# Causal, routed and relative-bias attention stages over one normalised residual stream

A Trainium2 kernel in Tile, and a series of changes to it. Each change is traced through the code, then its result is given.

The residual stream of 8 batches stays in the SBUF tile `xs`, and four stages update it in turn: causal attention, routed attention over the 256 top-ranked tokens of a batch, attention with a relative bias, and routed attention again. Before each stage, `bn_stats` and `inv_std` give every token of each 128-token chunk a mean and an inverse deviation, which `normed` applies on the Vector engine. TensorE does the transposes, projections and scores into PSUM; the Scalar engine takes the exponentials, and the two engines share the copies out of PSUM. Each stage is software-pipelined: the row maxima or the projections of a later group are issued ahead, and the value matmuls of a group are drained one to three steps late. Pools with one to four buffers per tag hold the tiles, and dependencies recorded per tile order the engines and the DMAs.

## The inputs

The reference program's inputs, by name, type and shape:

~~~text
L0_attn_a_x: float32 [8, 512, 256]
L0_attn_a_Wq: float32 [256, 256]
L0_attn_a_Wk: float32 [256, 256]
L0_attn_a_Wv: float32 [256, 256]
L0_attn_a_Wo: float32 [256, 256]
L0_attn_b_w_qkv: float32 [3072, 256]
L0_attn_b_w_out: float32 [256, 1024]
L0_attn_b_rel_bias: float32 [511, 16]
L0_ffn_Wg: float32 [256, 1]
L0_ffn_Wq: float32 [256, 256]
L0_ffn_Wk: float32 [256, 256]
L0_ffn_Wv: float32 [256, 256]
L0_ffn_Wo: float32 [256, 256]
~~~

## The kernel

This version passes the check below.

~~~python
from contextlib import ExitStack
import concourse.bass as bass
import concourse.tile as tile
from concourse import mybir
from concourse.masks import make_identity
from concourse._compat import with_exitstack
FP = mybir.dt.float32
BF = mybir.dt.bfloat16
AF = mybir.ActivationFunctionType
ALU = mybir.AluOpType
AX = mybir.AxisListType
PSUM = bass.MemoryType.PSUM
DRAM = bass.MemoryType.DRAM
P = 128
B, N, D = 8, 512, 256
H = 16
DH = 16
HG = 4
NG = H // HG
BAND = 32
VW = DH + 1
NC = N // P
NT = B * NC
KC = D // P
CAP = N // 2
CC = CAP // P
BD = 64
NP = H // 2
NREL = 511
TW = P * (NC - 1) + N
EPS = 1e-5
NEG = -1e30
@with_exitstack
def kernel_body(
    ctx: ExitStack,
    tc: tile.TileContext,
    x: bass.AP,
    a_qkv: bass.AP,
    a_o: bass.AP,
    rope_c: bass.AP,
    rope_s: bass.AP,
    f_g: bass.AP,
    f_q: bass.AP,
    f_k: bass.AP,
    f_v: bass.AP,
    f_o: bass.AP,
    b_qkv: bass.AP,
    b_o: bass.AP,
    b_rel: bass.AP,
    out: bass.AP,
):
    nc = tc.nc
    const = ctx.enter_context(tc.tile_pool(name="const", bufs=1))
    small = ctx.enter_context(tc.tile_pool(name="small", bufs=4))
    dram = ctx.enter_context(tc.tile_pool(name="dram", bufs=1, space=DRAM))
    xs = const.tile([P, NT, D], FP, name="xs")
    for b in range(B):
        eng = nc.sync if b % 2 == 0 else nc.scalar
        eng.dma_start(
            out=xs[:, b * NC : (b + 1) * NC, :],
            in_=x[b].rearrange("(c p) d -> p c d", p=P),
        )
    ident = const.tile([P, P], FP, name="ident")
    make_identity(nc, ident)
    def chunk_stats(mv, ti):
        st = small.tile([P, nc.vector.BN_STATS_DIM], FP, name="st")
        nc.vector.bn_stats(st, xs[:, ti, :])
        nc.vector.bn_aggr(mv[:, ti, :], st)
    def new_stats():
        return small.tile([P, NT, 2], FP, name="mv", bufs=2)
    def inv_std(mv):
        ve = small.tile([P, NT], FP, name="ve", bufs=2)
        nc.vector.tensor_scalar(ve, mv[:, :, 1], EPS, None, ALU.add)
        sd = small.tile([P, NT], FP, name="sd", bufs=2)
        nc.scalar.activation(sd, ve, AF.Sqrt)
        r0 = small.tile([P, NT], FP, name="r0", bufs=2)
        nc.vector.reciprocal(r0, sd)
        t = small.tile([P, NT], FP, name="tn", bufs=2)
        nc.vector.tensor_tensor(t, r0, r0, ALU.mult)
        nc.vector.tensor_tensor(t, t, ve, ALU.mult)
        nc.vector.tensor_scalar(t, t, -0.5, 1.5, ALU.mult, ALU.add)
        r1 = small.tile([P, NT], FP, name="r1", bufs=2)
        nc.vector.tensor_tensor(r1, r0, t, ALU.mult)
        return r1
    def normed(dst, ti, mv, rs):
        nc.vector.tensor_scalar(
            dst, xs[:, ti, :], mv[:, ti, 0:1], rs[:, ti : ti + 1], ALU.subtract, ALU.mult
        )
    def add_residual(ti, psum, mv):
        nc.vector.tensor_tensor(xs[:, ti, :], xs[:, ti, :], psum, ALU.add)
        if mv is not None:
            chunk_stats(mv, ti)
    turn = [0]
    def evacuate(dst, src):
        turn[0] += 1
        if turn[0] % 2:
            nc.scalar.copy(dst, src)
        else:
            nc.vector.tensor_copy(dst, src)
    def causal_stage(mv, mv_next):
        with ExitStack() as es:
            cst = es.enter_context(tc.tile_pool(name="a_const", bufs=1))
            p2 = es.enter_context(tc.tile_pool(name="a_2", bufs=2))
            p3 = es.enter_context(tc.tile_pool(name="a_3", bufs=3))
            ps_sc = es.enter_context(tc.tile_pool(name="a_sc", bufs=2, space=PSUM))
            ps_mm = es.enter_context(tc.tile_pool(name="a_mm", bufs=2, space=PSUM))
            ps_av = es.enter_context(tc.tile_pool(name="a_av", bufs=2, space=PSUM))
            wqkv = cst.tile([P, KC, 3 * D], FP, name="wqkv")
            nc.gpsimd.dma_start(out=wqkv, in_=a_qkv.rearrange("(k p) o -> p k o", p=P))
            rc = cst.tile([P, NC, 2, DH], FP, name="rc")
            nc.sync.dma_start(out=rc, in_=rope_c.rearrange("(c p) w d -> p c w d", p=P))
            rs_ = cst.tile([P, NC, 2, DH], FP, name="rs_")
            nc.sync.dma_start(out=rs_, in_=rope_s.rearrange("(c p) w d -> p c w d", p=P))
            wo = cst.tile([P, KC, D], FP, name="wo")
            nc.gpsimd.dma_start(out=wo, in_=a_o.rearrange("(k p) o -> p k o", p=P))
            identb = cst.tile([P, P], BF, name="identb")
            nc.vector.tensor_copy(identb, ident)
            mask_q = cst.tile([P, P], BF, name="mask_q")
            nc.gpsimd.memset(mask_q, 0.0)
            nc.gpsimd.affine_select(
                out=mask_q, in_=mask_q, compare_op=ALU.is_ge, fill=NEG,
                base=0, pattern=[[-1, P]], channel_multiplier=1,
            )
            mask_k = cst.tile([P, P], BF, name="mask_k")
            nc.gpsimd.memset(mask_k, 0.0)
            nc.gpsimd.affine_select(
                out=mask_k, in_=mask_k, compare_op=ALU.is_ge, fill=NEG,
                base=0, pattern=[[1, P]], channel_multiplier=-1,
            )
            pads = []
            for i in range(3):
                t = cst.tile([P, 2, H, BAND], FP, name=f"pad{i}")
                nc.gpsimd.memset(t, 0.0)
                nc.gpsimd.memset(t[:, 1, :, DH : DH + 1], 1.0)
                pads.append(t)
            mpads = []
            for i in range(3):
                t = cst.tile([P, NC, HG, BAND], FP, name=f"mpad{i}")
                nc.gpsimd.memset(t, 0.0)
                mpads.append(t)
            vaugs = []
            for i in range(2):
                t = cst.tile([P, NC, H, VW], FP, name=f"vaug{i}")
                nc.gpsimd.memset(t[:, :, :, DH:VW], 1.0)
                vaugs.append(t)
            rs = inv_std(mv)
            off = [0]
            for j in range(1, NC):
                off.append(off[-1] + N - P * (j - 1))
            PTW = off[-1] + P
            def project(b):
                qkT = p2.tile([P, 2 * NG, N], FP, name="qkT")
                vaug = vaugs[b % 2]
                for c in range(NC):
                    ti = b * NC + c
                    xn = p2.tile([P, D], FP, name="xn")
                    normed(xn, ti, mv, rs)
                    tp = ps_mm.tile([P, N], FP, name="mm")
                    for k in range(KC):
                        nc.tensor.transpose(tp[:, k * P : (k + 1) * P], xn[:, k * P : (k + 1) * P], ident)
                    xnT = p2.tile([P, KC, P], FP, name="xnT")
                    evacuate(xnT.rearrange("p k t -> p (k t)"), tp[:, : KC * P])
                    qk = ps_mm.tile([P, N], FP, name="mm")
                    for k in range(KC):
                        nc.tensor.matmul(qk, xnT[:, k, :], wqkv[:, k, : 2 * D], start=k == 0, stop=k == KC - 1)
                    vp = ps_mm.tile([P, N], FP, name="mm")
                    for k in range(KC):
                        nc.tensor.matmul(
                            vp[:, :D], xnT[:, k, :], wqkv[:, k, 2 * D :], start=k == 0, stop=k == KC - 1
                        )
                    nc.scalar.copy(vaug[:, c, :, 0:DH], vp[:, :D].rearrange("p (h d) -> p h d", d=DH))
                    qs = p2.tile([P, 2 * D], FP, name="qs")
                    nc.scalar.copy(qs, qk)
                    t1 = p2.tile([P, 2 * D], FP, name="t1")
                    nc.vector.tensor_tensor(
                        t1.rearrange("p (w h d) -> p w h d", w=2, d=DH),
                        qk.rearrange("p (w h d) -> p w h d", w=2, d=DH),
                        rc[:, c].unsqueeze(2).to_broadcast([P, 2, H, DH]),
                        ALU.mult,
                    )
                    t2 = p2.tile([P, 2 * D], FP, name="t2")
                    qv = qs.rearrange("p (w h i e) -> p w h i e", w=2, h=H, e=2)
                    tv = t2.rearrange("p (w h i e) -> p w h i e", w=2, h=H, e=2)
                    sv = rs_[:, c].rearrange("p w (i e) -> p w i e", e=2)
                    for e in range(2):
                        nc.gpsimd.tensor_tensor(
                            tv[:, :, :, :, e],
                            qv[:, :, :, :, 1 - e],
                            sv[:, :, :, e].unsqueeze(2).to_broadcast([P, 2, H, DH // 2]),
                            ALU.mult,
                        )
                    pad = pads[ti % 3]
                    nc.vector.tensor_tensor(
                        pad.rearrange("p w h d -> p (w h) d")[:, :, 0:DH],
                        t1.rearrange("p (w d) -> p w d", d=DH),
                        t2.rearrange("p (w d) -> p w d", d=DH),
                        ALU.add,
                    )
                    pt = ps_sc.tile([P, 2, N], FP, name="sc")
                    pf = pad.rearrange("p w (g h) d -> p (w g) (h d)", g=NG)
                    for m in range(2 * NG):
                        nc.tensor.transpose(
                            pt[:, m // NG, (m % NG) * P : (m % NG + 1) * P], pf[:, m, :], ident
                        )
                    for w in range(2):
                        evacuate(
                            qkT[:, w * NG : (w + 1) * NG, c * P : (c + 1) * P],
                            pt[:, w, :].rearrange("p (g t) -> p g t", g=NG),
                        )
                return qkT, vaug
            count = [0]
            def row_max(qkT, g):
                mp = mpads[count[0] % 3]
                count[0] += 1
                for a in range(NC):
                    nk = (a + 1) * P
                    for pr in range(HG // 2):
                        sc = ps_sc.tile([P, 2, N], FP, name="sc")
                        for j in range(2):
                            r = BAND * (2 * pr + j)
                            nc.tensor.matmul(
                                sc[:, j, :nk],
                                qkT[r : r + BAND, g, a * P : (a + 1) * P],
                                qkT[r : r + BAND, NG + g, :nk],
                                start=True, stop=False,
                            )
                        for j in range(2):
                            nc.tensor.matmul(sc[:, j, nk - P : nk], identb, mask_q, start=False, stop=True)
                        nc.vector.tensor_reduce(
                            mp[:, a, 2 * pr : 2 * pr + 2, DH], sc[:, :, :nk], AX.X, ALU.max
                        )
                mt = ps_mm.tile([P, N], FP, name="mm")
                for a in range(NC):
                    nc.tensor.transpose(
                        mt[:, a * P : (a + 1) * P], mp[:, a].rearrange("p h d -> p (h d)"), ident
                    )
                qa = p2.tile([P, N], FP, name="qa")
                nc.vector.tensor_tensor(qa, qkT[:, g, :], mt, ALU.subtract)
                return qa
            def weights(qkT, qa, g, pr):
                pT = p2.tile([P, 2, PTW], FP, name="pT")
                for j in range(NC):
                    nq = N - j * P
                    sc = ps_sc.tile([P, 2, N], FP, name="sc")
                    for h in range(2):
                        r = BAND * (2 * pr + h)
                        nc.tensor.matmul(
                            sc[:, h, :nq],
                            qkT[r : r + BAND, NG + g, j * P : (j + 1) * P],
                            qa[r : r + BAND, j * P :],
                            start=True, stop=False,
                        )
                    for h in range(2):
                        nc.tensor.matmul(sc[:, h, :P], identb, mask_k, start=False, stop=True)
                    nc.scalar.activation(pT[:, :, off[j] : off[j] + nq], sc[:, :, :nq], AF.Exp)
                return pT
            def values(pT, vaug, av, g, pr):
                for h in range(2):
                    hh = 2 * pr + h
                    for a in range(NC):
                        for j in range(a + 1):
                            o = off[j] + (a - j) * P
                            nc.tensor.matmul(
                                av[:, a, hh, :], pT[:, h, o : o + P], vaug[:, j, g * HG + hh, :],
                                start=j == 0, stop=j == a,
                            )
            def divide(av, on, g):
                ri = small.tile([P, NC, HG], FP, name="ri")
                nc.vector.reciprocal(ri, av[:, :, :, DH])
                nc.vector.tensor_tensor(
                    on[:, :, g * HG * DH : (g + 1) * HG * DH].rearrange("p a (h d) -> p a h d", d=DH),
                    av[:, :, :, 0:DH],
                    ri.unsqueeze(3).to_broadcast([P, NC, HG, DH]),
                    ALU.mult,
                )
            def finish(b, on):
                for a in range(NC):
                    tp = ps_mm.tile([P, N], FP, name="mm")
                    for k in range(KC):
                        nc.tensor.transpose(
                            tp[:, k * P : (k + 1) * P], on[:, a, k * P : (k + 1) * P], ident
                        )
                    oT = p2.tile([P, KC, P], FP, name="oT")
                    evacuate(oT.rearrange("p k t -> p (k t)"), tp[:, : KC * P])
                    yp = ps_mm.tile([P, N], FP, name="mm")
                    for k in range(KC):
                        nc.tensor.matmul(yp[:, :D], oT[:, k, :], wo[:, k, :], start=k == 0, stop=k == KC - 1)
                    add_residual(b * NC + a, yp[:, :D], mv_next)
            groups = [(b, g) for b in range(B) for g in range(NG)]
            state = {0: project(0)}
            ahead = row_max(state[0][0], 0)
            late = None
            def drain(late):
                pT, vaug, av, on, b, g, pr = late
                values(pT, vaug, av, g, pr)
                if pr == HG // 2 - 1:
                    divide(av, on, g)
                    if g == NG - 1:
                        finish(b, on)
            on = None
            for n, (b, g) in enumerate(groups):
                qkT, vaug = state[b]
                qa = ahead
                if g == 0:
                    on = p2.tile([P, NC, D], FP, name="on")
                if g == NG // 2 and b + 1 < B:
                    state[b + 1] = project(b + 1)
                if n + 1 < len(groups):
                    b1, g1 = groups[n + 1]
                    ahead = row_max(state[b1][0], g1)
                avt = ps_av.tile([P, N], FP, name="av")
                av = avt[:, : NC * HG * VW].rearrange("p (a h d) -> p a h d", a=NC, h=HG)
                for pr in range(HG // 2):
                    pT = weights(qkT, qa, g, pr)
                    if late is not None:
                        drain(late)
                    late = (pT, vaug, av, on, b, g, pr)
            drain(late)
    fw = {}
    def load_routed():
        cst = const
        fw["q"] = cst.tile([P, KC, NG, P], FP, name="fwq")
        nc.gpsimd.dma_start(out=fw["q"], in_=f_q.rearrange("(k p) (g o) -> p k g o", p=P, g=NG))
        fw["k"] = cst.tile([P, KC, NG, P], FP, name="fwk")
        nc.gpsimd.dma_start(out=fw["k"], in_=f_k.rearrange("(k p) (g o) -> p k g o", p=P, g=NG))
        fw["v"] = cst.tile([P, KC, D], FP, name="fwv")
        nc.gpsimd.dma_start(out=fw["v"], in_=f_v.rearrange("(k p) o -> p k o", p=P))
        fw["o"] = cst.tile([P, KC, D], FP, name="fwo")
        nc.gpsimd.dma_start(out=fw["o"], in_=f_o.rearrange("(k p) o -> p k o", p=P))
        fw["g"] = cst.tile([P, D], FP, name="fwg")
        nc.gpsimd.dma_start(out=fw["g"], in_=f_g.rearrange("d o -> o d").partition_broadcast(P))
        fw["before"] = cst.tile([P, TW], FP, name="before")
        nc.gpsimd.memset(fw["before"], 1.0)
        nc.gpsimd.affine_select(
            out=fw["before"], in_=fw["before"], compare_op=ALU.is_gt, fill=0.0,
            base=P * (NC - 1), pattern=[[-1, TW]], channel_multiplier=1,
        )
        fw["row"] = cst.tile([P, CAP], FP, name="iota_row")
        nc.gpsimd.iota(
            fw["row"], pattern=[[1, CAP]], base=0, channel_multiplier=0,
            allow_small_or_imprecise_dtypes=True,
        )
        fw["col"] = cst.tile([P, CC], FP, name="iota_col")
        nc.gpsimd.iota(
            fw["col"], pattern=[[P, CC]], base=0, channel_multiplier=1,
            allow_small_or_imprecise_dtypes=True,
        )
        fw["ones"] = cst.tile([P, 1], FP, name="band_one")
        tmp = cst.tile([P, HG], FP, name="band_tmp")
        nc.vector.tensor_copy(
            tmp, ident.rearrange("p (g d) -> p g d", d=BAND)[:, :, DH]
        )
        nc.vector.tensor_reduce(fw["ones"], tmp, AX.X, ALU.add)
    def routed_stage(mv, mv_next):
        with ExitStack() as es:
            cst = es.enter_context(tc.tile_pool(name="f_const", bufs=1))
            p1 = es.enter_context(tc.tile_pool(name="f_1", bufs=1))
            p2 = es.enter_context(tc.tile_pool(name="f_2", bufs=2))
            ps_sc = es.enter_context(tc.tile_pool(name="f_sc", bufs=2, space=PSUM))
            ps_mm = es.enter_context(tc.tile_pool(name="f_mm", bufs=2, space=PSUM))
            ps_av = es.enter_context(tc.tile_pool(name="f_av", bufs=2, space=PSUM))
            mpads = []
            for i in range(3):
                t = cst.tile([P, CC, HG, BAND], FP, name=f"fmpad{i}")
                nc.gpsimd.memset(t, 0.0)
                mpads.append(t)
            vaugs = []
            for i in range(2):
                t = cst.tile([P, CC, H, VW], FP, name=f"fvaug{i}")
                nc.gpsimd.memset(t[:, :, :, DH:VW], 1.0)
                vaugs.append(t)
            rs = inv_std(mv)
            def spread(src):
                tp = ps_mm.tile([P, N], FP, name="mm")
                for c in range(NC):
                    nc.tensor.transpose(
                        tp[:, c * P : (c + 1) * P], src[:, c : c + 1].to_broadcast([P, P]), ident
                    )
                return tp
            def route(b):
                xn = p1.tile([P, NC, D], FP, name="xn")
                z = small.tile([P, NC], FP, name="z", bufs=2)
                junk = p1.tile([P, N], FP, name="junk")
                for c in range(NC):
                    normed(xn[:, c, :], b * NC + c, mv, rs)
                    nc.vector.tensor_tensor_reduce(
                        out=junk[:, :D], in0=xn[:, c, :], in1=fw["g"], scale=1.0, scalar=0.0,
                        op0=ALU.mult, op1=ALU.add, accum_out=z[:, c : c + 1],
                    )
                gate = small.tile([P, NC], FP, name="gate", bufs=2)
                nc.scalar.activation(gate, z, AF.Exp, scale=-1.0)
                nc.vector.tensor_scalar(gate, gate, 1.0, None, ALU.add)
                nc.vector.reciprocal(gate, gate)
                zb = spread(z)
                ra = small.tile([P, NC], FP, name="ra", bufs=2)
                rb = small.tile([P, NC], FP, name="rb", bufs=2)
                for c in range(NC):
                    u = P * (NC - 1 - c)
                    nc.vector.tensor_scalar(
                        junk, zb, z[:, c : c + 1], None, ALU.is_gt, ALU.add, accum_out=ra[:, c : c + 1]
                    )
                    nc.vector.scalar_tensor_tensor(
                        out=junk, in0=zb, scalar=z[:, c : c + 1], in1=fw["before"][:, u : u + N],
                        op0=ALU.is_equal, op1=ALU.mult, accum_out=rb[:, c : c + 1],
                    )
                rank = small.tile([P, NC], FP, name="rank", bufs=2)
                nc.vector.tensor_tensor(rank, ra, rb, ALU.add)
                pick = p1.tile([P, NC, CAP], FP, name="pick")
                for c in range(NC):
                    nc.vector.tensor_scalar(pick[:, c, :], fw["row"], rank[:, c : c + 1], None, ALU.is_equal)
                rr = spread(rank)
                put = p2.tile([P, CC, N], FP, name="put")
                for cc in range(CC):
                    nc.vector.tensor_scalar(put[:, cc, :], rr, fw["col"][:, cc : cc + 1], None, ALU.is_equal)
                xp = ps_mm.tile([P, N], FP, name="mm")
                for k in range(KC):
                    for c in range(NC):
                        nc.tensor.matmul(
                            xp[:, k * CAP : (k + 1) * CAP], xn[:, c, k * P : (k + 1) * P], pick[:, c, :],
                            start=c == 0, stop=c == NC - 1,
                        )
                xsel = p1.tile([P, KC, CAP], FP, name="xsel")
                evacuate(xsel.rearrange("p k t -> p (k t)"), xp)
                qT = p2.tile([P, NG, CAP], FP, name="qT")
                kT = p2.tile([P, NG, CAP], FP, name="kT")
                for w, dst in (("q", qT), ("k", kT)):
                    for g0 in range(0, NG, 2):
                        pp = ps_mm.tile([P, N], FP, name="mm")
                        for gi in range(2):
                            for k in range(KC):
                                nc.tensor.matmul(
                                    pp[:, gi * CAP : (gi + 1) * CAP], fw[w][:, k, g0 + gi, :], xsel[:, k, :],
                                    start=k == 0, stop=k == KC - 1,
                                )
                        d = dst[:, g0 : g0 + 2, :].rearrange("p g t -> p (g t)")
                        if w == "q":
                            nc.vector.tensor_scalar(d, pp, DH**-0.5, None, ALU.mult)
                        else:
                            nc.scalar.activation(d, pp, AF.Identity, bias=fw["ones"])
                vaug = vaugs[b % 2]
                vp = ps_mm.tile([P, N], FP, name="mm")
                for cc in range(CC):
                    for k in range(KC):
                        nc.tensor.matmul(
                            vp[:, cc * D : (cc + 1) * D], xsel[:, k, cc * P : (cc + 1) * P], fw["v"][:, k, :],
                            start=k == 0, stop=k == KC - 1,
                        )
                evacuate(
                    vaug.rearrange("p c h d -> p (c h) d")[:, :, 0:DH],
                    vp.rearrange("p (c d) -> p c d", d=DH),
                )
                return qT, kT, vaug, put, gate
            count = [0]
            def row_max(qT, kT, g):
                mp = mpads[count[0] % 3]
                count[0] += 1
                for pr in range(HG // 2):
                    sct = ps_sc.tile([P, 2, N], FP, name="sc")
                    sc = sct.rearrange("p h (a t) -> p h a t", a=CC)
                    for a in range(CC):
                        for h in range(2):
                            r = BAND * (2 * pr + h)
                            nc.tensor.matmul(
                                sc[:, h, a, :],
                                qT[r : r + BAND, g, a * P : (a + 1) * P],
                                kT[r : r + BAND, g, :],
                                start=True, stop=True,
                            )
                    nc.vector.tensor_reduce(
                        mp[:, :, 2 * pr : 2 * pr + 2, DH].rearrange("p a h -> p h a"), sc, AX.X, ALU.max
                    )
                mt = ps_mm.tile([P, N], FP, name="mm")
                for a in range(CC):
                    nc.tensor.transpose(
                        mt[:, a * P : (a + 1) * P], mp[:, a].rearrange("p h d -> p (h d)"), ident
                    )
                qa = p2.tile([P, CAP], FP, name="qa")
                nc.vector.tensor_tensor(qa, qT[:, g, :], mt[:, :CAP], ALU.subtract)
                return qa
            def weights(kT, qa, g, pr):
                pT = p2.tile([P, 2, CC, CAP], FP, name="pT")
                sct = ps_sc.tile([P, 2, N], FP, name="sc")
                sc = sct.rearrange("p h (a t) -> p h a t", a=CC)
                for j in range(CC):
                    for h in range(2):
                        r = BAND * (2 * pr + h)
                        nc.tensor.matmul(
                            sc[:, h, j, :],
                            kT[r : r + BAND, g, j * P : (j + 1) * P],
                            qa[r : r + BAND, :],
                            start=True, stop=True,
                        )
                nc.scalar.activation(
                    pT.rearrange("p h a t -> p (h a t)"), sct.rearrange("p h t -> p (h t)"), AF.Exp
                )
                return pT
            def drain(late):
                pT, s, av, on, b, g, pr = late
                for h in range(2):
                    hh = 2 * pr + h
                    for a in range(CC):
                        for j in range(CC):
                            nc.tensor.matmul(
                                av[:, a, hh, :], pT[:, h, j, a * P : (a + 1) * P], s[2][:, j, g * HG + hh, :],
                                start=j == 0, stop=j == CC - 1,
                            )
                if pr == HG // 2 - 1:
                    ri = small.tile([P, CC, HG], FP, name="fri")
                    nc.vector.reciprocal(ri, av[:, :, :, DH])
                    nc.vector.tensor_tensor(
                        on[:, :, g * HG * DH : (g + 1) * HG * DH].rearrange("p a (h d) -> p a h d", d=DH),
                        av[:, :, :, 0:DH],
                        ri.unsqueeze(3).to_broadcast([P, CC, HG, DH]),
                        ALU.mult,
                    )
                    if g == NG - 1:
                        finish(b, on, s[3], s[4])
            def finish(b, on, put, gate):
                oT = p1.tile([P, KC, N], FP, name="oT")
                for k in range(KC):
                    sp = ps_mm.tile([P, N], FP, name="mm")
                    for cc in range(CC):
                        nc.tensor.matmul(
                            sp, on[:, cc, k * P : (k + 1) * P], put[:, cc, :],
                            start=cc == 0, stop=cc == CC - 1,
                        )
                    evacuate(oT[:, k, :], sp)
                for c in range(NC):
                    ti = b * NC + c
                    yp = ps_mm.tile([P, N], FP, name="mm")
                    for k in range(KC):
                        nc.tensor.matmul(
                            yp[:, :D], oT[:, k, c * P : (c + 1) * P], fw["o"][:, k, :],
                            start=k == 0, stop=k == KC - 1,
                        )
                    nc.vector.scalar_tensor_tensor(
                        out=xs[:, ti, :], in0=yp[:, :D], scalar=gate[:, c : c + 1], in1=xs[:, ti, :],
                        op0=ALU.mult, op1=ALU.add,
                    )
                    if mv_next is not None:
                        chunk_stats(mv_next, ti)
                if mv_next is None:
                    nc.sync.dma_start(
                        out=out[b].rearrange("(c p) d -> p c d", p=P),
                        in_=xs[:, b * NC : (b + 1) * NC, :],
                    )
            groups = [(b, g) for b in range(B) for g in range(NG)]
            state = {0: route(0)}
            ahead = row_max(state[0][0], state[0][1], 0)
            late = None
            on = None
            for n, (b, g) in enumerate(groups):
                s = state[b]
                qa = ahead
                if g == 0:
                    on = p1.tile([P, CC, D], FP, name="on")
                if g == NG // 2 and b + 1 < B:
                    state[b + 1] = route(b + 1)
                if n + 1 < len(groups):
                    b1, g1 = groups[n + 1]
                    ahead = row_max(state[b1][0], state[b1][1], g1)
                avt = ps_av.tile([P, N], FP, name="av")
                av = avt[:, : CC * HG * VW].rearrange("p (a h d) -> p a h d", a=CC, h=HG)
                for pr in range(HG // 2):
                    pT = weights(s[1], qa, g, pr)
                    if late is not None:
                        drain(late)
                    late = (pT, s, av, on, b, g, pr)
            drain(late)
    bw = {}
    def load_biased(pool):
        bw["qkv"] = pool.tile([P, KC, 3, H * BD], FP, name="bwqkv")
        for w in (2, 0, 1):
            nc.gpsimd.dma_start(
                out=bw["qkv"][:, :, w, :],
                in_=b_qkv.rearrange("(k p) (w o) -> p k w o", p=P, w=3)[:, :, w, :],
            )
        bw["o"] = pool.tile([P, NP, D], FP, name="bwo")
        nc.gpsimd.dma_start(out=bw["o"], in_=b_o.rearrange("(k p) o -> p k o", p=P))
        ext = pool.tile([H, 2 * N], FP, name="ext")
        nc.sync.dma_start(out=ext[:, :NREL], in_=b_rel)
        nc.vector.tensor_copy(
            ext[:, NREL:], ext[:, NREL - 1 : NREL].to_broadcast([H, 2 * N - NREL])
        )
        dext = dram.tile([H, 2 * N], FP, name="dext")
        nc.sync.dma_start(out=dext, in_=ext)
        rows = dram.tile([H, P, 2 * N], FP, name="rows")
        bw["bias"] = pool.tile([P, H, TW], FP, name="bias")
        for h in range(H):
            eng = nc.sync if h % 2 == 0 else nc.scalar
            eng.dma_start(out=rows[h], in_=dext[h].partition_broadcast(P))
            row = rows[h]
            src = bass.AP(row.tensor, row.offset + P - 1, [[2 * N - 1, P], [1, TW]])
            eng.dma_start(out=bw["bias"][:, h, :], in_=src)
    def biased_stage(mv, mv_next):
        with ExitStack() as es:
            p1 = es.enter_context(tc.tile_pool(name="b_1", bufs=1))
            p2 = es.enter_context(tc.tile_pool(name="b_2", bufs=2))
            p3 = es.enter_context(tc.tile_pool(name="b_3", bufs=3))
            ps_s = es.enter_context(tc.tile_pool(name="b_s", bufs=2, space=PSUM))
            ps_t = es.enter_context(tc.tile_pool(name="b_t", bufs=2, space=PSUM))
            ps_mm = es.enter_context(tc.tile_pool(name="b_mm", bufs=2, space=PSUM))
            ps_av = es.enter_context(tc.tile_pool(name="b_av", bufs=2, space=PSUM))
            rs = inv_std(mv)
            HALF = NP // 2
            HW = HALF * 2 * BD
            def transposed(b):
                xnT = p2.tile([P, KC, N], FP, name="xnT")
                for c in range(NC):
                    xn = p2.tile([P, D], FP, name="xn")
                    normed(xn, b * NC + c, mv, rs)
                    tp = ps_mm.tile([P, N], FP, name="mm")
                    for k in range(KC):
                        nc.tensor.transpose(tp[:, k * P : (k + 1) * P], xn[:, k * P : (k + 1) * P], ident)
                    evacuate(
                        xnT[:, :, c * P : (c + 1) * P],
                        tp[:, : KC * P].rearrange("p (k t) -> p k t", k=KC),
                    )
                return xnT
            def value_half(xnT, half):
                v = p2.tile([P, NC, HW], FP, name="v")
                for c in range(NC):
                    vp = ps_mm.tile([P, N], FP, name="mm")
                    for k in range(KC):
                        nc.tensor.matmul(
                            vp, xnT[:, k, c * P : (c + 1) * P],
                            bw["qkv"][:, k, 2, half * HW : (half + 1) * HW],
                            start=k == 0, stop=k == KC - 1,
                        )
                    evacuate(v[:, c, :], vp)
                return v
            def queries_keys(xnT, hp):
                got = []
                for w in range(2):
                    pp = ps_mm.tile([P, N], FP, name="mm")
                    for k in range(KC):
                        nc.tensor.matmul(
                            pp, bw["qkv"][:, k, w, hp * P : (hp + 1) * P], xnT[:, k, :],
                            start=k == 0, stop=k == KC - 1,
                        )
                    t = p2.tile([P, N], FP, name="qT" if w == 0 else "kT")
                    if w == 0:
                        nc.scalar.mul(t, pp, BD**-0.5)
                    else:
                        nc.vector.tensor_copy(t, pp)
                    got.append(t)
                return got
            def unit_weights(u):
                qT, kT = u["qk"]
                r, a, h = u["j"] * BD, u["a"], u["h"]
                sp = ps_s.tile([P, N], FP, name="s")
                nc.tensor.matmul(
                    sp, qT[r : r + BD, a * P : (a + 1) * P], kT[r : r + BD, :], start=True, stop=True
                )
                s = p3.tile([P, N], FP, name="s", bufs=4)
                nm = small.tile([P, 1], FP, name="nm")
                m0 = P * (NC - 1 - a)
                nc.vector.tensor_tensor_reduce(
                    out=s, in0=sp, in1=bw["bias"][:, h, m0 : m0 + N], scale=-1.0, scalar=3.0e38,
                    op0=ALU.add, op1=ALU.min, accum_out=nm,
                )
                nc.scalar.activation(
                    s, s, AF.Exp, bias=nm, scale=-1.0, accum_out=u["sums"][:, a, u["j"] : u["j"] + 1]
                )
                u["s"] = s
            def unit_turn(u):
                tp = ps_t.tile([P, N], FP, name="t")
                for kc in range(NC):
                    nc.tensor.transpose(tp[:, kc * P : (kc + 1) * P], u["s"][:, kc * P : (kc + 1) * P], ident)
                u["pT"] = p3.tile([P, N], FP, name="pT")
                evacuate(u["pT"], tp)
            def unit_values(u):
                hv = (u["h"] % (2 * HALF)) * BD
                for kc in range(NC):
                    nc.tensor.matmul(
                        u["av"][:, u["a"], u["j"], :], u["pT"][:, kc * P : (kc + 1) * P],
                        u["v"][:, kc, hv : hv + BD],
                        start=kc == 0, stop=kc == NC - 1,
                    )
                if u["last"]:
                    end_pair(u)
            def end_pair(u):
                ri = small.tile([P, NC, 2], FP, name="bri")
                nc.vector.reciprocal(ri, u["sums"])
                on = p2.tile([P, NC, 2 * BD], FP, name="on")
                nc.vector.tensor_tensor(
                    on.rearrange("p a (h d) -> p a h d", h=2), u["av"],
                    ri.unsqueeze(3).to_broadcast([P, NC, 2, BD]), ALU.mult,
                )
                tp = ps_mm.tile([P, N], FP, name="mm")
                for a in range(NC):
                    nc.tensor.transpose(tp[:, a * P : (a + 1) * P], on[:, a, :], ident)
                hp = u["hp"]
                evacuate(u["oT"][:, hp % HALF, :], tp)
                if hp % HALF == HALF - 1:
                    half = hp // HALF
                    for a in range(NC):
                        yp = ps_mm.tile([P, N], FP, name="mm")
                        for i in range(HALF):
                            nc.tensor.matmul(
                                yp[:, :D], u["oT"][:, i, a * P : (a + 1) * P], bw["o"][:, half * HALF + i, :],
                                start=i == 0, stop=i == HALF - 1,
                            )
                        add_residual(u["b"] * NC + a, yp[:, :D], mv_next if half == 1 else None)
            queue = []
            def push(u):
                queue.append(u)
                unit_weights(u)
                if len(queue) > 2:
                    unit_turn(queue[-3])
                if len(queue) > 3:
                    unit_values(queue.pop(0))
            pairs = [(b, hp) for b in range(B) for hp in range(NP)]
            xnT = transposed(0)
            v = value_half(xnT, 0)
            qk = queries_keys(xnT, 0)
            oT = None
            for n, (b, hp) in enumerate(pairs):
                if hp % HALF == 0:
                    oT = p1.tile([P, HALF, N], FP, name="oT")
                avt = ps_av.tile([P, N], FP, name="av")
                av = avt.rearrange("p (a h d) -> p a h d", a=NC, h=2)
                sums = small.tile([P, NC, 2], FP, name="sums")
                cur, vcur = qk, v
                for i in range(2 * NC):
                    j, a = i // NC, i % NC
                    push(dict(
                        b=b, hp=hp, h=2 * hp + j, j=j, a=a, qk=cur, v=vcur, av=av, oT=oT, sums=sums,
                        last=i == 2 * NC - 1,
                    ))
                    if i == NC and n + 1 < len(pairs):
                        b1, hp1 = pairs[n + 1]
                        if hp1 == 0:
                            xnT = transposed(b1)
                        if hp1 % HALF == 0:
                            v = value_half(xnT, hp1 // HALF)
                        qk = queries_keys(xnT, hp1)
            unit_turn(queue[-2])
            unit_values(queue.pop(0))
            unit_turn(queue[-1])
            unit_values(queue.pop(0))
            unit_values(queue.pop(0))
    mvs = [new_stats(), new_stats()]
    for ti in range(NT):
        chunk_stats(mvs[0], ti)
    causal_stage(mvs[0], mvs[1])
    load_routed()
    with tc.tile_pool(name="b_const", bufs=1) as b_const:
        load_biased(b_const)
        mv2 = new_stats()
        routed_stage(mvs[1], mv2)
        mv3 = new_stats()
        biased_stage(mv2, mv3)
    routed_stage(mv3, None)
def kernel(
    L0_attn_a_x, L0_attn_a_Wq, L0_attn_a_Wk, L0_attn_a_Wv, L0_attn_a_Wo, L0_attn_b_w_qkv,
    L0_attn_b_w_out, L0_attn_b_rel_bias, L0_ffn_Wg, L0_ffn_Wq, L0_ffn_Wk, L0_ffn_Wv, L0_ffn_Wo,
):
    import numpy as np
    import concourse.bacc as bacc
    from concourse.bass_utils import run_bass_kernel_spmd
    def laid(a):
        return np.ascontiguousarray(a)
    def banded(w):
        t = np.zeros((D, H, BAND), w.dtype)
        t[:, :, :DH] = np.asarray(w).reshape(D, H, DH)
        return t.reshape(D, H * BAND)
    freq = 10000.0 ** (-np.arange(DH // 2) * (2.0 / DH))
    ang = np.arange(N)[:, None] * freq[None, :]
    cos, sin = np.repeat(np.cos(ang), 2, axis=1), np.repeat(np.sin(ang), 2, axis=1)
    sin[:, 0::2] *= -1.0
    scale = np.array([DH**-0.5, 1.0])[None, :, None]
    rope_c = (cos[:, None, :] * scale).astype(np.float32)
    rope_s = (sin[:, None, :] * scale).astype(np.float32)
    wq, wk, wv = (np.asarray(w).T for w in (L0_attn_a_Wq, L0_attn_a_Wk, L0_attn_a_Wv))
    b_qkv = np.asarray(L0_attn_b_w_qkv).reshape(BD, 3, H, D).transpose(3, 1, 2, 0).reshape(D, 3 * H * BD)
    ins = {
        "x": laid(L0_attn_a_x),
        "a_qkv": laid(np.concatenate([wq, wk, wv], axis=1)),
        "a_o": laid(np.asarray(L0_attn_a_Wo).T),
        "rope_c": rope_c,
        "rope_s": rope_s,
        "f_g": laid(L0_ffn_Wg),
        "f_q": banded(L0_ffn_Wq),
        "f_k": banded(L0_ffn_Wk),
        "f_v": laid(L0_ffn_Wv),
        "f_o": laid(L0_ffn_Wo),
        "b_qkv": laid(b_qkv),
        "b_o": laid(np.asarray(L0_attn_b_w_out).T),
        "b_rel": laid(np.asarray(L0_attn_b_rel_bias).T),
    }
    nc = bacc.Bacc("TRN2", target_bir_lowering=False, num_devices=1)
    arrays, args = {}, []
    for name, a in ins.items():
        arrays[f"in_{name}_dram"] = a
        args.append(
            nc.dram_tensor(f"in_{name}_dram", a.shape, mybir.dt.from_np(a.dtype), kind="ExternalInput").ap()
        )
    args.append(nc.dram_tensor("out_0_dram", (B, N, D), FP, kind="ExternalOutput").ap())
    with tile.TileContext(nc) as tc:
        kernel_body(tc, *args)
    r = run_bass_kernel_spmd(nc, [arrays], core_ids=[0])
    return r.results[0]["out_0_dram"]
~~~

## The check

Each version is built for the chip and then run in the instruction-level simulator with its race detector on. The run must end, and the outputs must be finite and agree with the reference within bounds. A version can fail by a data race (a PSUM bank conflict among them), a semaphore race, a deadlock, NaN or inf, wrong values, a read of memory that it has not written, or a refusal by the build. The simulator fills memory that was never written with NaN and refuses most reads of bytes that still belong to an earlier tile. Tile gives a tile its slot at its first write; tiles of one tag take their slots in the order in which the code first writes them, while other ready work may be reordered; a deadlock over slots is found when the kernel is built.

## Change 1, to the kernel above

This one passes the check and is taken as given; a later change starts from it.

~~~diff
--- before.py
+++ after.py
@@ -97,6 +97,41 @@
             nc.scalar.copy(dst, src)
         else:
             nc.vector.tensor_copy(dst, src)
+    fw = {}
+    def load_routed():
+        cst = const
+        fw["q"] = cst.tile([P, KC, NG, P], FP, name="fwq")
+        nc.gpsimd.dma_start(out=fw["q"], in_=f_q.rearrange("(k p) (g o) -> p k g o", p=P, g=NG))
+        fw["k"] = cst.tile([P, KC, NG, P], FP, name="fwk")
+        nc.gpsimd.dma_start(out=fw["k"], in_=f_k.rearrange("(k p) (g o) -> p k g o", p=P, g=NG))
+        fw["v"] = cst.tile([P, KC, D], FP, name="fwv")
+        nc.gpsimd.dma_start(out=fw["v"], in_=f_v.rearrange("(k p) o -> p k o", p=P))
+        fw["o"] = cst.tile([P, KC, D], FP, name="fwo")
+        nc.gpsimd.dma_start(out=fw["o"], in_=f_o.rearrange("(k p) o -> p k o", p=P))
+        fw["g"] = cst.tile([P, D], FP, name="fwg")
+        nc.gpsimd.dma_start(out=fw["g"], in_=f_g.rearrange("d o -> o d").partition_broadcast(P))
+        fw["before"] = cst.tile([P, TW], FP, name="before")
+        nc.gpsimd.memset(fw["before"], 1.0)
+        nc.gpsimd.affine_select(
+            out=fw["before"], in_=fw["before"], compare_op=ALU.is_gt, fill=0.0,
+            base=P * (NC - 1), pattern=[[-1, TW]], channel_multiplier=1,
+        )
+        fw["row"] = cst.tile([P, CAP], FP, name="iota_row")
+        nc.gpsimd.iota(
+            fw["row"], pattern=[[1, CAP]], base=0, channel_multiplier=0,
+            allow_small_or_imprecise_dtypes=True,
+        )
+        fw["col"] = cst.tile([P, CC], FP, name="iota_col")
+        nc.gpsimd.iota(
+            fw["col"], pattern=[[P, CC]], base=0, channel_multiplier=1,
+            allow_small_or_imprecise_dtypes=True,
+        )
+        fw["ones"] = cst.tile([P, 1], FP, name="band_one")
+        tmp = cst.tile([P, HG], FP, name="band_tmp")
+        nc.vector.tensor_copy(
+            tmp, ident.rearrange("p (g d) -> p g d", d=BAND)[:, :, DH]
+        )
+        nc.vector.tensor_reduce(fw["ones"], tmp, AX.X, ALU.add)
     def causal_stage(mv, mv_next):
         with ExitStack() as es:
             cst = es.enter_context(tc.tile_pool(name="a_const", bufs=1))
~~~

## Change 2, on top of change 1

~~~diff
--- before.py
+++ after.py
@@ -68,20 +68,22 @@
         nc.vector.bn_aggr(mv[:, ti, :], st)
     def new_stats():
         return small.tile([P, NT, 2], FP, name="mv", bufs=2)
-    def inv_std(mv):
-        ve = small.tile([P, NT], FP, name="ve", bufs=2)
-        nc.vector.tensor_scalar(ve, mv[:, :, 1], EPS, None, ALU.add)
-        sd = small.tile([P, NT], FP, name="sd", bufs=2)
+    def inv_std(r, mv, part):
+        shape = [P, part.stop - part.start]
+        ve = small.tile(shape, FP, name="ve", bufs=2)
+        nc.vector.tensor_scalar(ve, mv[:, part, 1], EPS, None, ALU.add)
+        sd = small.tile(shape, FP, name="sd", bufs=2)
         nc.scalar.activation(sd, ve, AF.Sqrt)
-        r0 = small.tile([P, NT], FP, name="r0", bufs=2)
+        r0 = small.tile(shape, FP, name="r0", bufs=2)
         nc.vector.reciprocal(r0, sd)
-        t = small.tile([P, NT], FP, name="tn", bufs=2)
+        t = small.tile(shape, FP, name="tn", bufs=2)
         nc.vector.tensor_tensor(t, r0, r0, ALU.mult)
         nc.vector.tensor_tensor(t, t, ve, ALU.mult)
         nc.vector.tensor_scalar(t, t, -0.5, 1.5, ALU.mult, ALU.add)
-        r1 = small.tile([P, NT], FP, name="r1", bufs=2)
-        nc.vector.tensor_tensor(r1, r0, t, ALU.mult)
-        return r1
+        nc.vector.tensor_tensor(r[:, part], r0, t, ALU.mult)
+    def new_inv_std():
+        return small.tile([P, NT], FP, name="rs", bufs=2)
+    WHOLE = slice(0, NT)
     def normed(dst, ti, mv, rs):
         nc.vector.tensor_scalar(
             dst, xs[:, ti, :], mv[:, ti, 0:1], rs[:, ti : ti + 1], ALU.subtract, ALU.mult
@@ -136,7 +138,6 @@
         with ExitStack() as es:
             cst = es.enter_context(tc.tile_pool(name="a_const", bufs=1))
             p2 = es.enter_context(tc.tile_pool(name="a_2", bufs=2))
-            p3 = es.enter_context(tc.tile_pool(name="a_3", bufs=3))
             ps_sc = es.enter_context(tc.tile_pool(name="a_sc", bufs=2, space=PSUM))
             ps_mm = es.enter_context(tc.tile_pool(name="a_mm", bufs=2, space=PSUM))
             ps_av = es.enter_context(tc.tile_pool(name="a_av", bufs=2, space=PSUM))
@@ -178,7 +179,12 @@
                 t = cst.tile([P, NC, H, VW], FP, name=f"vaug{i}")
                 nc.gpsimd.memset(t[:, :, :, DH:VW], 1.0)
                 vaugs.append(t)
-            rs = inv_std(mv)
+            rs = new_inv_std()
+            def stats_of(part):
+                for ti in range(part.start, part.stop):
+                    chunk_stats(mv, ti)
+                inv_std(rs, mv, part)
+            stats_of(slice(0, NC))
             off = [0]
             for j in range(1, NC):
                 off.append(off[-1] + N - P * (j - 1))
@@ -323,6 +329,8 @@
                     add_residual(b * NC + a, yp[:, :D], mv_next)
             groups = [(b, g) for b in range(B) for g in range(NG)]
             state = {0: project(0)}
+            stats_of(slice(NC, NT))
+            load_routed()
             ahead = row_max(state[0][0], 0)
             late = None
             def drain(late):
@@ -404,7 +412,8 @@
                 t = cst.tile([P, CC, H, VW], FP, name=f"fvaug{i}")
                 nc.gpsimd.memset(t[:, :, :, DH:VW], 1.0)
                 vaugs.append(t)
-            rs = inv_std(mv)
+            rs = new_inv_std()
+            inv_std(rs, mv, WHOLE)
             def spread(src):
                 tp = ps_mm.tile([P, N], FP, name="mm")
                 for c in range(NC):
@@ -636,7 +645,8 @@
             ps_t = es.enter_context(tc.tile_pool(name="b_t", bufs=2, space=PSUM))
             ps_mm = es.enter_context(tc.tile_pool(name="b_mm", bufs=2, space=PSUM))
             ps_av = es.enter_context(tc.tile_pool(name="b_av", bufs=2, space=PSUM))
-            rs = inv_std(mv)
+            rs = new_inv_std()
+            inv_std(rs, mv, WHOLE)
             HALF = NP // 2
             HW = HALF * 2 * BD
             def transposed(b):
@@ -776,10 +786,7 @@
             unit_values(queue.pop(0))
             unit_values(queue.pop(0))
     mvs = [new_stats(), new_stats()]
-    for ti in range(NT):
-        chunk_stats(mvs[0], ti)
     causal_stage(mvs[0], mvs[1])
-    load_routed()
     with tc.tile_pool(name="b_const", bufs=1) as b_const:
         load_biased(b_const)
         mv2 = new_stats()
~~~

The change computes the first stage's statistics inside `causal_stage` in two parts, around `project(0)`, and moves the `load_routed` call there too. Two things are to be checked: whether each column of `mv` and `rs` is written, from `xs` before its residual, ahead of the `normed` that reads it, and whether the `fw` filled inside `causal_stage` still holds its tiles when `routed_stage` reads it.

`stats_of(slice(0, NC))` writes columns 0 to 3 of `mv` and `rs`, the ones `project(0)` reads. `stats_of(slice(NC, NT))` writes columns 4 to 31 next. The following reader, `project(1)`, is called at `g == NG // 2`, the third group, below that line. The first residual reaches `xs` in `finish(0, on)`, after group 3 of batch 0. All 32 `bn_stats` reads precede it in the code, and the recorded dependency on `xs` holds each residual write back until the reads of its chunk are done.

`causal_stage(mvs[0], mvs[1])` executes below both definitions, so `fw` and `load_routed` are the second pair by then, and `routed_stage` closes over the same names. `cst = const` puts ten differently named tiles in a pool with `bufs=1`, entered on `ctx`, which outlives the stage's `es`. One call writes each, and nothing else takes those slots. With `xs` and the causal pools they need about 170 KiB a partition, below the 208 KiB usable by the SBUF page of the Trainium skill. The removed `p3` held no tile.

Verdict: it passes the check.

Result: the version passed the check.

## Change 3, to the kernel above

~~~diff
--- before.py
+++ after.py
@@ -584,13 +584,11 @@
         )
         dext = dram.tile([H, 2 * N], FP, name="dext")
         nc.sync.dma_start(out=dext, in_=ext)
-        rows = dram.tile([H, P, 2 * N], FP, name="rows")
         bw["bias"] = pool.tile([P, H, TW], FP, name="bias")
+        flat = dext[:, :]
         for h in range(H):
             eng = nc.sync if h % 2 == 0 else nc.scalar
-            eng.dma_start(out=rows[h], in_=dext[h].partition_broadcast(P))
-            row = rows[h]
-            src = bass.AP(row.tensor, row.offset + P - 1, [[2 * N - 1, P], [1, TW]])
+            src = bass.AP(flat.tensor, flat.offset + h * 2 * N + P - 1, [[-1, P], [1, TW]])
             eng.dma_start(out=bw["bias"][:, h, :], in_=src)
     def biased_stage(mv, mv_next):
         with ExitStack() as es:
~~~

The change drops the DRAM tile `rows` and loads each head of `bw["bias"]` straight from `dext` through a hand-built pattern whose first step is -1. Two things are to be checked: whether that pattern stays inside row `h` of `dext` and gives each partition the values it had before, and whether every load through `flat` is ordered after the DMA that writes `dext`.

Partition `p` and element `m` read `dext` at `h * 2 * N + P - 1 - p + m`. With `p` up to 127 and `m` up to 895, the place within the row runs from 0 to 1022, inside 1024 elements. The removed pattern stepped 1023 per partition through 128 copies of that row, reaching place `127 - p + m` of copy `p`: the same values.

`flat.tensor` is the tensor of `dext`, written by `nc.sync.dma_start(out=dext, in_=ext)` on an earlier line. Each load reads its bytes, so the recorded dependency orders the load behind that write.

The sign of the first step decides. `[[-1, P], [1, TW]]` walks DRAM backwards in dim 0, the dim matched with the 128 partitions of `bw["bias"][:, h, :]`. The build accepts a descending DRAM step in later dims alone. The two dims cannot fold into one, since that needs an outer step of 896. All 16 passes of `eng.dma_start(out=bw["bias"][:, h, :], in_=src)` carry this pattern, so the kernel cannot be compiled.

Verdict: the build refuses it.

Result: the version was refused by the build.

~~~text
ValueError: I-6511: neuron-cc cannot compile the DMA traced at kernel.py:592. Its source access pattern on dext_6507 is [[-1, 128], [1, 896]] ([step, count] in elements, after Bass reshaped it to match the other side), starting at element 1151. Dim 0 has a step of -1, and only a later dim may step backwards through DRAM. Issue one DMA for each step of dim 0, or copy in forward order and reorder afterwards (a matmul with a flipped identity reverses the partitions of finite values).
  line 800, in kernel: r = run_bass_kernel_spmd(nc, [arrays], core_ids=[0])
~~~

## Change 4, to the kernel above

~~~diff
--- before.py
+++ after.py
@@ -62,6 +62,8 @@
         )
     ident = const.tile([P, P], FP, name="ident")
     make_identity(nc, ident)
+    eps = const.tile([P, 1], FP, name="eps")
+    nc.gpsimd.memset(eps, EPS)
     def chunk_stats(mv, ti):
         st = small.tile([P, nc.vector.BN_STATS_DIM], FP, name="st")
         nc.vector.bn_stats(st, xs[:, ti, :])
@@ -584,13 +586,11 @@
         )
         dext = dram.tile([H, 2 * N], FP, name="dext")
         nc.sync.dma_start(out=dext, in_=ext)
-        rows = dram.tile([H, P, 2 * N], FP, name="rows")
         bw["bias"] = pool.tile([P, H, TW], FP, name="bias")
+        flat = dext[:, :]
         for h in range(H):
             eng = nc.sync if h % 2 == 0 else nc.scalar
-            eng.dma_start(out=rows[h], in_=dext[h].partition_broadcast(P))
-            row = rows[h]
-            src = bass.AP(row.tensor, row.offset + P - 1, [[2 * N - 1, P], [1, TW]])
+            src = bass.AP(flat.tensor, flat.offset + h * 2 * N + P - 1, [[-1, P], [1, TW]])
             eng.dma_start(out=bw["bias"][:, h, :], in_=src)
     def biased_stage(mv, mv_next):
         with ExitStack() as es:
~~~

The change adds a `const` tile `eps` filled by a GpSimd memset, and loads `bw["bias"]` directly from `dext` with a partition step of -1 in place of the DRAM tile `rows`. Two things are to be checked: whether `eps` can be allocated and written without disturbing any other tile, and whether the loads through `flat` are ordered after the write of `dext` and fetch the intended elements.

`eps` is a [128, 1] fp32 tile under its own tag in `const`, 4 bytes a partition in a slot that no other name shares. `nc.gpsimd.memset(eps, EPS)` is its only access; `inv_std` still passes `EPS` as an immediate. The tile disturbs nothing.

`nc.sync.dma_start(out=dext, in_=ext)` precedes the loop, and `flat.tensor` is the tensor of `dext`, so the recorded dependency puts each load behind that write. Partition `p`, element `m` fetches place `127 - p + m` of row `h`, from 0 to 127 + 895 = 1022 of 1024. These are the elements that copy `p` in `rows` supplied through the step of 1023.

The form of the pattern is what breaks. In `[[-1, P], [1, TW]]` the descending step is in dim 0, with 128 entries facing the 128 partitions of `bw["bias"][:, h, :]`. The build takes a DMA that runs backwards through DRAM in a later dim only. Steps -1 and 1 with a count of 896 cannot merge into a single dim either. `eng.dma_start(out=bw["bias"][:, h, :], in_=src)` therefore cannot be compiled for any of the 16 heads.

Verdict: the build refuses it.

Result: the version was refused by the build.

~~~text
ValueError: I-6513: neuron-cc cannot compile the DMA traced at kernel.py:594. Its source access pattern on dext_6509 is [[-1, 128], [1, 896]] ([step, count] in elements, after Bass reshaped it to match the other side), starting at element 1151. Dim 0 has a step of -1, and only a later dim may step backwards through DRAM. Issue one DMA for each step of dim 0, or copy in forward order and reorder afterwards (a matmul with a flipped identity reverses the partitions of finite values).
  line 802, in kernel: r = run_bass_kernel_spmd(nc, [arrays], core_ids=[0])
~~~
